# A change to a kernel

A Trainium2 kernel in Tile for eight cores. Each change is traced through the code before it is run; then its result is given, and at the end why.

## The inputs

From the reference program:

~~~python
kernel_name = 'mk_xattn_ffn_d1_seqx_r4_4e5ba6'
~~~

The reference program's inputs, by name, type and shape, before any split over the cores:

~~~text
x: bfloat16 [8, 112, 256]
ctx_768: bfloat16 [8, 375, 192]
L0_xattn_Wq: bfloat16 [256, 256]
L0_xattn_bq: bfloat16 [256]
L0_xattn_Wk: bfloat16 [192, 256]
L0_xattn_bk: bfloat16 [256]
L0_xattn_Wv: bfloat16 [192, 256]
L0_xattn_bv: bfloat16 [256]
L0_xattn_Wo: bfloat16 [256, 256]
L0_xattn_bo: bfloat16 [256]
L0_ffn_W_exp: bfloat16 [256, 1024]
L0_ffn_b_exp: bfloat16 [1024]
L0_ffn_up_weights: bfloat16 [10, 512, 2, 2]
L0_ffn_up_bias: bfloat16 [1024]
L0_ffn_down_weights: bfloat16 [10, 512, 2, 2]
L0_ffn_W_con: bfloat16 [1024, 256]
L0_ffn_b_con: bfloat16 [256]
L0_ffn_down_bias: bfloat16 [256]
~~~

## The kernel

This version passes the check below.

~~~python
import numpy as np
import ml_dtypes
import concourse.bass as bass
from concourse import masks, mybir
BF = mybir.dt.bfloat16
F32 = mybir.dt.float32
ALU = mybir.AluOpType
ACTF = mybir.ActivationFunctionType
T, D, S, CK, H, DH = 112, 256, 375, 192, 16, 16
KP, NCH = 125, 3
I32 = mybir.dt.int32
ET = mybir.EngineType
LENG = [ET.PE, ET.Activation, ET.DVE]
ENGS = {ET.PE, ET.Activation, ET.DVE, ET.Pool, ET.SP}
ALLC = ("core_a", "core_b", "hbm")
def input_shard_spec():
    return {
        "x": (ALLC, None, None),
        "ctx_768": (ALLC, None, None),
        "L0_ffn_W_exp": (None, ALLC),
        "L0_ffn_b_exp": (ALLC,),
        "L0_ffn_up_bias": (ALLC,),
    }
def _block_consts():
    c = np.zeros((128, 7 * 128 + 127), np.float32)
    b, r = np.arange(128)[:, None] // 64, np.arange(128)[:, None] % 64
    i = np.arange(128)[None, :]
    for s in range(7):
        c[:, 128 * s : 128 * s + 128] = ((i >> (s + 1)) == (r >> s)) & (((i >> s) & 1) == b)
        n = 1 << s
        c[:, 896 + n - 1 : 896 + 2 * n - 1] = (r % n) == np.arange(n)[None, :]
    return c.astype(ml_dtypes.bfloat16)
def _sel_consts():
    c = np.zeros((8, 24, 4, 28), np.float32)
    for core in range(8):
        k0, k1, k2 = core & 1, (core >> 1) & 1, core >> 2
        for i0 in range(2):
            c[core, 8 + 2 * k1 + k0, 2 * k2 + i0, i0] = 1
            c[core, 12 + 2 * k2 + k1, 2 * i0 + k0, 14 + i0] = 1
            for i1 in range(2):
                c[core, 4 + 2 * i0 + k0, 2 * k1 + i1, 2 + 2 * i1 + i0] = 1
                c[core, 12 + 4 + 2 * k2 + i0, 2 * i1 + k1, 14 + 2 + 2 * i1 + i0] = 1
                for i2 in range(2):
                    c[core, 2 * i0 + i1, 2 * k0 + i2, 6 + 4 * i2 + 2 * i1 + i0] = 1
                    c[core, 12 + 8 + 2 * i1 + i0, 2 * i2 + k2, 14 + 6 + 4 * i2 + 2 * i1 + i0] = 1
    return c.reshape(8 * 24, 112).astype(ml_dtypes.bfloat16)
SAFE = 72.0
def kernel(tc, ins, outs):
    nc = tc.nc
    out = outs[0]
    V, A, G, PE, SP = nc.vector, nc.scalar, nc.gpsimd, nc.tensor, nc.sync
    consts = _block_consts()
    ctab = nc.inline_tensor(np.ascontiguousarray(consts[:, 0:896]), name="ctab")
    dtab = nc.inline_tensor(np.ascontiguousarray(consts[:, 896:]), name="dtab")
    stab = nc.inline_tensor(_sel_consts(), name="stab")
    with (
        tc.sbuf_pool(name="sb", bufs=1) as sb,
        tc.psum_pool(name="ps", bufs=2) as psS,
        tc.psum_pool(name="po", bufs=1) as psO,
        tc.psum_pool(name="pm", bufs=2) as psM,
        tc.psum_pool(name="pf", bufs=1) as psF,
    ):
        def pm(shape, dt=F32):
            return psM.tile(shape, dt, name="pm")
        def pf(shape, dt=F32):
            return psF.tile(shape, dt, name="pf")
        def psc_tile(p=128):
            return psS.tile([p, 2, 512], F32, name="psc")
        def st(shape, dt, name):
            return sb.tile(shape, dt, name=name)
        x_sb = st([T, D], BF, "x_sb")
        ctx_sb = st([KP, NCH, CK], BF, "ctx_sb")
        cst = st([128, 896], BF, "cst")
        dlt = st([128, 127], BF, "dlt")
        sel = st([24, 112], BF, "sel")
        wq = st([128, 2, D], BF, "wq")
        wk = st([96, 2, D], BF, "wk")
        wv = st([96, 2, D], BF, "wv")
        wo = st([128, 2, D], BF, "wo")
        bcol = [st([128, 2], BF, f"bcol{i}") for i in range(2)]
        b32 = [st([128, 2], F32, f"b32{i}") for i in range(2)]
        bvb = st([KP, D], BF, "bvb")
        bxb = st([T, 3, D], BF, "bxb")
        xb = st([T, D], F32, "xb")
        bcd = st([T, D], F32, "bcd")
        x1c = st([T, D], F32, "x1c")
        wex = st([128, 2, 128], BF, "wex")
        wexT = st([128, 257], BF, "wexT")
        wco = st([128, 8, D], BF, "wco")
        upb = st([1, 128], BF, "upb")
        w789r = st([24, 512], BF, "w789r")
        wrow = st([14, 256], BF, "wrow")
        idt = st([128, 128], BF, "idt")
        hmask = st([128, 4], BF, "hmask")
        vaug = st([KP, NCH, H, 17], BF, "vaug")
        zer = st([128, 512], BF, "zer")
        dummy = st([1, 2], F32, "dummy")
        epst = st([T, 1], F32, "epst")
        hm8 = st([128, 8], BF, "hm8")
        absb = st([128, 2], BF, "absb")
        kmax = [st([128, 1], F32, f"kmax{i}") for i in range(2)]
        qmax = [st([128, 1], BF, f"qmax{i}") for i in range(2)]
        hk = [st([128, 8], BF, f"hk{i}") for i in range(2)]
        bmax = [st([KP, 1], F32, f"bmax{i}") for i in range(2)]
        shf = [st([KP, 1], F32, f"shf{i}") for i in range(2)]
        epsd = st([1, H, 17], BF, "epsd")
        ones1 = st([1, T], BF, "ones1")
        flag = st([1, 1], I32, "flag")
        ident = idt[:]
        ws = (ins["L0_ffn_up_weights"], ins["L0_ffn_down_weights"])
        g_s = st([128, 257], BF, "g_s")
        g_r = st([128, 8, 257], BF, "g_r")
        u_s = st([128, 2, 128], BF, "u_s")
        u_r = st([128, 2, 8, 128], BF, "u_r")
        b_s = st([1, 128], BF, "b_s")
        b_r = st([8, 128], BF, "b_r")
        d_s = st([128, D], BF, "d_s")
        d_r = st([128, 8, D], BF, "d_r")
        y_s = st([T, D], BF, "y_s")
        y_r = st([T, 8, D], BF, "y_r")
        kT = [st([128, KP * NCH], BF, f"kT{i}") for i in range(2)]
        qb = st([128, 2, 4, T], BF, "qb")
        ctxT = st([96, 2, KP * NCH], BF, "ctxT")
        xnT = st([128, 2, T], BF, "xnT")
        attn = st([T, H, DH], BF, "attn")
        rden = st([T, H], F32, "rden")
        attnT = st([128, 2, T], BF, "attnT")
        x1 = st([T, D], F32, "x1")
        xn2T = st([128, 2, T], BF, "xn2T")
        gT = st([128, 8, T], BF, "gT")
        def col(i):
            return ins[i].rearrange("(k p) -> p k", k=2)
        def lnorm(src, name, after_stats=None):
            sta = st([T, 6], F32, name + "st")
            mv = st([T, 2], F32, name + "mv")
            sd = st([T, 1], F32, name + "sd")
            rs = st([T, 1], F32, name + "rs")
            o = st([T, D], BF, name + "o")
            V.bn_stats(out=sta[:], in_=src)
            V.bn_aggr(out=mv[:], in_=sta[:])
            A.activation(sd[:], mv[:, 1:2], ACTF.Sqrt, bias=epst[:])
            if after_stats:
                after_stats()
            V.reciprocal(rs[:], sd[:])
            V.tensor_scalar(out=o[:], in0=src, scalar1=mv[:, 0:1], scalar2=rs[:], op0=ALU.subtract, op1=ALU.mult)
            return o
        cctx = tc.collective(
            replica_groups=[list(range(8))],
            shared_outs=[g_r[:], u_r[:], b_r[:], d_r[:], y_r[:]],
            sems=5,
        )
        with tc.manual_schedule(engines=ENGS), cctx as cc:
            def rowb(n, p):
                return ins[n].rearrange("(o n) -> o n", o=1).to_broadcast([p, D])
            A.dma_start(out=x_sb[:], in_=ins["x"][0])
            SP.dma_start(out=ctx_sb[:], in_=ins["ctx_768"][0].rearrange("(p c) d -> p c d", c=NCH))
            A.dma_start(out=wk[:], in_=ins["L0_xattn_Wk"].rearrange("(k p) n -> p k n", k=2))
            A.dma_start(out=wq[:], in_=ins["L0_xattn_Wq"].rearrange("(k p) n -> p k n", k=2))
            masks.make_identity(nc, idt[:])
            G.dma_start(out=bcol[1][:], in_=col("L0_xattn_bk"))
            G.dma_start(out=bcol[0][:], in_=col("L0_xattn_bq"))
            G.memset(ones1[:], 1.0)
            G.memset(epsd[:], 0.0)
            G.memset(epsd[:, :, 16:17], 1e-30)
            pid = SP.partition_id()
            for m in range(2):
                SP.dma_start(out=wrow[7 * m : 7 * m + 7, :], in_=ws[m][0:7, bass.ds(pid * 64, 64)].rearrange("s r a b -> s (r a b)"))
            SP.dma_start(out=dlt[:], in_=dtab[:, :])
            SP.dma_start(out=cst[:], in_=ctab[:, :])
            for m in range(2):
                SP.dma_start(out=w789r[12 * m : 12 * m + 12, :], in_=ws[m][7:10].rearrange("s (q p) a b -> (s q) (p a b)", q=4))
            SP.dma_start(out=sel[:], in_=stab[bass.ds(pid * 24, 24), :])
            SP.dma_start(out=wv[:], in_=ins["L0_xattn_Wv"].rearrange("(k p) n -> p k n", k=2))
            SP.dma_start(out=bvb[:], in_=rowb("L0_xattn_bv", KP))
            SP.dma_start(out=wex[:], in_=ins["L0_ffn_W_exp"].rearrange("(k p) n -> p k n", k=2))
            SP.dma_start(out=wexT[:, 256:257], in_=ins["L0_ffn_b_exp"].rearrange("(p o) -> p o", o=1))
            SP.dma_start(out=wo[:], in_=ins["L0_xattn_Wo"].rearrange("(k p) n -> p k n", k=2))
            SP.dma_start(out=wco[:], in_=ins["L0_ffn_W_con"].rearrange("(g p) c -> p g c", g=8))
            for i, n in enumerate(("L0_xattn_bo", "L0_ffn_b_con", "L0_ffn_down_bias")):
                SP.dma_start(out=bxb[:, i], in_=rowb(n, T))
            SP.dma_start(out=upb[:], in_=ins["L0_ffn_up_bias"].rearrange("(o n) -> o n", o=1))
            V.memset(zer[:], 0.0)
            V.memset(dummy[:], 1.0)
            V.memset(epst[:], 1e-5)
            def fill(n, out):
                for _ in range(n):
                    PE.matmul(out[:, 0:512], zer[:, 0 : out.shape[0]], zer[:], start=True, stop=True)
            A.activation(dummy[:, 1:2], dummy[:, 0:1], ACTF.Sqrt)
            V.tensor_reduce(out=hmask[:], in_=idt[:].rearrange("p (s h e) -> p h s e", s=2, h=4), axis=mybir.AxisListType.XY, op=ALU.max)
            V.memset(vaug[:, :, :, 16:17], 1.0)
            V.tensor_reduce(out=hm8[:], in_=idt[:].rearrange("p (h e) -> p h e", e=16), axis=mybir.AxisListType.X, op=ALU.max)
            V.tensor_single_scalar(out=hm8[:], in_=hm8[:], scalar=-0.25, op=ALU.mult)
            def ctx_t():
                pcs = [pm([96, NCH, 128], BF), pf([96, NCH, 128], BF)]
                for k in range(2):
                    for c in range(NCH):
                        PE.transpose(pcs[k][:, c, 0:KP], ctx_sb[:, c, 96 * k : 96 * k + 96], ident[:KP, :KP])
                ctv = ctxT[:].rearrange("p k (c n) -> p k c n", c=NCH)
                return ctv, pcs
            def kproj(g, pk, k):
                PE.matmul(pk, wk[:, k, 128 * g : 128 * g + 128], ctxT[:, k], start=(k == 0), stop=(k == 1))
            def kevac(g, pk):
                V.tensor_scalar(out=kT[g][:], in0=pk, scalar1=b32[1][:, g : g + 1], scalar2=None, op0=ALU.add)
            def qproj(g, pq):
                for k in range(2):
                    PE.matmul(pq[:], wq[:, k, 128 * g : 128 * g + 128], xnT[:, k], start=(k == 0), stop=(k == 1))
            def qevac(g, pq):
                V.scalar_tensor_tensor(
                    out=qb[:, g],
                    in0=pq[:].unsqueeze(1).to_broadcast([128, 4, T]),
                    scalar=b32[0][:, g : g + 1],
                    in1=hmask[:].unsqueeze(2).to_broadcast([128, 4, T]),
                    op0=ALU.add,
                    op1=ALU.mult,
                )
            def kbound(i):
                V.tensor_reduce(out=kmax[i][:], in_=kT[i][:], axis=mybir.AxisListType.X, op=ALU.max, apply_absolute_value=True)
            def khead(i):
                V.tensor_scalar(out=hk[i][:], in0=hm8[:], scalar1=kmax[i][:], scalar2=None, op0=ALU.mult)
            def qbound(g, pq):
                V.tensor_reduce(out=qmax[g][:], in_=pq[:], axis=mybir.AxisListType.X, op=ALU.max, apply_absolute_value=True)
            def bound(g, pb):
                PE.matmul(pb, qmax[g][:].to_broadcast([128, KP]), hk[g][:], start=True, stop=False)
                PE.matmul(pb, absb[:, g : g + 1].to_broadcast([128, KP]), hk[g][:], start=False, stop=True)
            def shift(i, pb):
                V.tensor_reduce(out=bmax[i][:], in_=pb, axis=mybir.AxisListType.X, op=ALU.min)
                V.tensor_scalar(out=shf[i][:], in0=bmax[i][:], scalar1=SAFE, scalar2=0.0, op0=ALU.add, op1=ALU.min)
            def vproj(c, pv):
                for k in range(2):
                    PE.matmul(pv, ctxT[:, k, KP * c : KP * c + KP], wv[:, k], start=(k == 0), stop=(k == 1))
            def vevac(c, pv):
                V.tensor_tensor(
                    out=vaug[:, c, :, 0:16],
                    in0=pv.rearrange("p (h d) -> p h d", h=H),
                    in1=bvb[:].rearrange("p (h d) -> p h d", h=H),
                    op=ALU.add,
                )
            pe, ps = {}, {}
            def scores(g, c):
                psc = psc_tile(KP)
                for q in range(2):
                    PE.matmul(
                        psc[:, q, 0:448],
                        kT[g][64 * q : 64 * q + 64, KP * c : KP * c + KP],
                        qb[64 * q : 64 * q + 64, g],
                        start=True,
                        stop=True,
                    )
                ps[g, c] = psc
            def exps(g, c):
                psc = ps[g, c]
                pexp = st([KP, 8, T], BF, f"pexp{g}{c}")
                A.activation(pexp[:].rearrange("p (q h) t -> p q (h t)", q=2), psc[:, :, 0:448], ACTF.Exp, bias=shf[g][:], scale=0.25)
                pe[g, c] = pexp
            def pvmm(g, c, po):
                for h in range(8):
                    PE.matmul(po[:, 8 * g + h], pe[g, c][:, h], vaug[:, c, 8 * g + h], start=False, stop=(g == 1 and c == 2 and h == 7))
            def norm(po):
                V.reciprocal(rden[:], po[:, :, 16])
                V.tensor_tensor(out=attn[:], in0=po[:, :, 0:16], in1=rden[:].unsqueeze(2).to_broadcast([T, H, 16]), op=ALU.mult)
                pa = pm([128, 2, T], BF)
                for g in range(2):
                    PE.transpose(pa[:, g], attn[:, 8 * g : 8 * g + 8].rearrange("p h d -> p (h d)"), ident[:T, :T])
                V.tensor_copy(attnT[:], pa[:])
            wsel = st([128, 2, 2, 7], BF, "wsel")
            wexp = st([128, 508], BF, "wexp")
            c78 = st([128, 2, 2, 2], F32, "c78")
            call = st([128, 2, 2, 4], F32, "call")
            c7s = st([128, 2, 14], F32, "c7s")
            dc = st([128, 2, 8, 128], BF, "dc")
            ta = st([128, 2, 64], F32, "ta")
            tb = st([128, 2, 64], F32, "tb")
            mfull = st([128, 2, 128], BF, "mfull")
            mdT = st([128, 128], BF, "mdT")
            xs = st([128, 256], BF, "xs")
            def pick():
                pw = pf([128, 2, 14])
                for a in range(2):
                    for b in range(2):
                        PE.matmul(
                            pw[64 * b : 64 * b + 64, a],
                            wrow[:].rearrange("s (r e) -> s r e", e=4)[:, :, 2 * a + b],
                            idt[0:14, 0:14],
                            start=(a == 0),
                            stop=(a == 1),
                        )
                V.tensor_copy(wsel[:].rearrange("p a m s -> p a (m s)"), pw[:])
            def expand():
                for s in range(7):
                    n = 1 << s
                    G.tensor_tensor(
                        out=wexp[:, 4 * n - 4 : 8 * n - 4].rearrange("p (m a q) -> p m a q", m=2, a=2),
                        in0=wsel[:, :, :, s].rearrange("p a m -> p m a").unsqueeze(3).to_broadcast([128, 2, 2, n]),
                        in1=dlt[:, n - 1 : 2 * n - 1].unsqueeze(1).unsqueeze(1).to_broadcast([128, 2, 2, n]),
                        op=ALU.mult,
                    )
            def compose(mid, between):
                pfs = pf([128, 508])
                for s in range(7):
                    n = 1 << s
                    seg = slice(4 * n - 4, 8 * n - 4)
                    PE.matmul(pfs[:, seg], cst[:, 128 * s : 128 * s + 128], wexp[:, seg], start=(s == 0), stop=(s == 6))
                mid()
                V.tensor_copy(ta[:, :, 0:2], pfs[:, 0:4].rearrange("p (m a) -> p m a", m=2))
                cur, nxt = ta, tb
                between = dict(between)
                for s in range(1, 7):
                    if s in between:
                        between[s]()
                    n = 1 << s
                    dst = mfull if s == 6 else nxt
                    V.tensor_tensor(
                        out=dst[:, :, 0 : 2 * n].rearrange("p m (a q) -> p m a q", a=2),
                        in0=cur[:, :, 0:n].unsqueeze(2).to_broadcast([128, 2, 2, n]),
                        in1=pfs[:, 4 * n - 4 : 8 * n - 4].rearrange("p (m a q) -> p m a q", m=2, a=2),
                        op=ALU.mult,
                    )
                    cur, nxt = nxt, cur
            def cross_mm():
                pcs = pf([128, 28])
                for e in range(4):
                    PE.matmul(pcs[:], w789r[:].rearrange("r (p e) -> r p e", e=4)[:, :, e], sel[:, 28 * e : 28 * e + 28], start=(e == 0), stop=(e == 3))
                return pcs
            def cross_evac(pcs):
                V.tensor_copy(c7s[:], pcs[:].rearrange("p (m v) -> p m v", m=2))
            def cross():
                G.tensor_tensor(
                    out=c78[:],
                    in0=c7s[:, :, 2:6].rearrange("p m (a g) -> p m a g", a=2),
                    in1=c7s[:, :, 0:2].unsqueeze(2).to_broadcast([128, 2, 2, 2]),
                    op=ALU.mult,
                )
                G.tensor_tensor(
                    out=call[:],
                    in0=c7s[:, :, 6:14].rearrange("p m (a g) -> p m a g", a=2),
                    in1=c78[:].rearrange("p m a g -> p m (a g)").unsqueeze(2).to_broadcast([128, 2, 2, 4]),
                    op=ALU.mult,
                )
            def diags_v(m):
                for g in range(8):
                    V.tensor_scalar(out=dc[:, m, g], in0=ident, scalar1=call[:].rearrange("p m a g -> p m (a g)")[:, m, g : g + 1], scalar2=None, op0=ALU.mult)
            def diags(m):
                G.tensor_tensor(
                    out=dc[:, m],
                    in0=ident.unsqueeze(1).to_broadcast([128, 8, 128]),
                    in1=call[:].rearrange("p m a g -> p m (a g)")[:, m].unsqueeze(2).to_broadcast([128, 8, 128]),
                    op=ALU.mult,
                )
            def wex_t():
                pw = pm([128, 2, 128], BF)
                for k in range(2):
                    PE.transpose(pw[:, k], wex[:, k], ident)
                V.tensor_copy(wexT[:, 0:256].rearrange("p (k n) -> p k n", k=2), pw[:])
            def gmap():
                pg = pf([128, 257])
                PE.matmul(pg[:], mfull[:, 0], wexT[:], start=True, stop=True)
                V.tensor_copy(g_s[:], pg[:])
            def ei(b):
                return 4 * (b & 1) + 2 * ((b >> 1) & 1) + (b >> 2)
            def pofill(n, start=False):
                for _ in range(n):
                    PE.matmul(po[:, 272:512], zer[:, 0:T], zer[:, 0:240], start=start, stop=start)
            psc0, psc1 = psc_tile(), psc_tile()
            fill(5, psc0[:, 0])
            ctv, pcs = ctx_t()
            fill(1, psc0[:, 1])
            G.tensor_copy(b32[1][:], bcol[1][:])
            G.tensor_copy(b32[0][:], bcol[0][:])
            xn = lnorm(x_sb[:], "ln1", lambda: V.tensor_copy(ctv[:, 0], pcs[0][:, :, 0:KP]))
            A.copy(ctv[:, 1], pcs[1][:, :, 0:KP])
            pk = pm([128, KP * NCH])
            px = pm([128, 2, T], BF)
            kproj(0, pk[:], 0)
            kproj(0, pk[:], 1)
            A.activation(kT[0][:], pk[:], ACTF.Identity, bias=b32[1][:, 0:1])
            A.activation(absb[:], b32[0][:], ACTF.Abs)
            A.activation(dummy[:, 1:2], kT[0][0:1, 0:1], ACTF.Exp)
            for k in range(2):
                PE.transpose(px[:, k], xn[:, 128 * k : 128 * k + 128], ident[:T, :T])
            V.tensor_copy(xnT[:], px[:])
            pick()
            expand()
            kbound(0)
            pk1 = psc1[:, 0, 0 : KP * NCH]
            pq = [pm([128, T]), pm([128, T])]
            fill(1, psc0[:, 1])
            qproj(0, pq[0])
            qbound(0, pq[0])
            khead(0)
            qevac(0, pq[0])
            kproj(1, pk1, 0)
            kproj(1, pk1, 1)
            A.activation(kT[1][:], pk1, ACTF.Identity, bias=b32[1][:, 1:2])
            qproj(1, pq[1])
            qs1 = st([128, T], BF, "qs1")
            A.activation(qs1[:], pq[1][:], ACTF.Identity, bias=b32[0][:, 1:2])
            fill(2, psc0[:, 1])
            pb = psO.tile([KP, 512], F32, name="po")
            bound(0, pb[:, 0:8])
            px7 = cross_mm()
            shift(0, pb[:, 0:8])
            scores(0, 0)
            exps(0, 0)
            scores(0, 1)
            exps(0, 1)
            pv = [None] * 3
            qbound(1, qs1)
            G.tensor_tensor(out=qb[:, 1], in0=qs1[:].unsqueeze(1).to_broadcast([128, 4, T]), in1=hmask[:].unsqueeze(2).to_broadcast([128, 4, T]), op=ALU.mult)
            pv[0] = pm([KP, D])
            vproj(0, pv[0][:])
            kbound(1)
            cross_evac(px7)
            khead(1)
            vevac(0, pv[0][:])
            cross()
            diags(1)
            diags(0)
            po = psO.tile([T, 512], F32, name="po")
            pov = po[:, 0:272].rearrange("p (h e) -> p h e", h=H)
            PE.matmul(po[:, 0:272], ones1[:], epsd[:].rearrange("o h e -> o (h e)"), start=True, stop=False)
            def mid():
                pb2 = pm([KP, 8])
                pv[1] = pm([KP, D])
                bound(1, pb2[:])
                shift(1, pb2[:])
                scores(0, 2)
                exps(0, 2)
                vproj(1, pv[1][:])
                vevac(1, pv[1][:])
                pvmm(0, 0, pov)
                scores(1, 0)
                exps(1, 0)
                V.tensor_scalar(out=flag[:], in0=shf[0][0:1, :], scalar1=shf[1][0:1, :], scalar2=0.0, op0=ALU.add, op1=ALU.is_lt)
                pv[2] = pm([KP, D])
                vproj(2, pv[2][:])
            compose(mid, {3: wex_t, 5: lambda: vevac(2, pv[2][:])})
            scores(1, 1)
            exps(1, 1)
            pvmm(0, 1, pov)
            pX = pm([128, 256])
            def xmm(lo, hi):
                for g in range(lo, hi):
                    PE.matmul(pX[:], dc[:, 1, g], wco[:, g], start=(g == 0), stop=(g == 7))
            scores(1, 2)
            exps(1, 2)
            A.activation(dummy[:, 1:2], pe[1, 2][0:1, 0, 0:1], ACTF.Sqrt)
            unsafe = nc.values_load(flag[0:1, 0:1], engines=LENG, min_val=0, max_val=1)
            xmm(0, 4)
            gmap()
            n = cc.remote_dma_broadcast_einops(g_r[:], g_s[:], remote_sem=cc.sems[0], repeat="R p f -> S p R f")
            pvmm(0, 2, pov)
            G.tensor_tensor(out=xb[:], in0=x_sb[:], in1=bxb[:, 0], op=ALU.add)
            G.tensor_tensor(out=bcd[:], in0=bxb[:, 1], in1=bxb[:, 2], op=ALU.add)
            pvmm(1, 0, pov)
            pvmm(1, 1, pov)
            pmt = pf([128, 128], BF)
            PE.transpose(pmt[:], mfull[:, 1], ident)
            V.tensor_copy(mdT[:], pmt[:])
            pvmm(1, 2, pov)
            xmm(4, 8)
            A.copy(xs[:], pX[:])
            V.reciprocal(rden[:], pov[:, :, 16])
            V.tensor_tensor(out=attn[:], in0=pov[:, :, 0:16], in1=rden[:].unsqueeze(2).to_broadcast([T, H, 16]), op=ALU.mult)
            cc.wait_inc(cc.sems[0], n, acquire=[g_r[:]])
            pus = psc_tile()
            fill(2, pus[:, 1])
            def usum(k):
                for r in range(8):
                    PE.matmul(pus[:, 0, 128 * k : 128 * k + 128], g_r[:, r, 128 * k : 128 * k + 128], dc[:, 0, ei(r)], start=(r == 0 and k == 0), stop=(r == 7 and k == 1))
            def attn_t():
                pa = pm([128, 2, T], BF)
                for g in range(2):
                    PE.transpose(pa[:, g], attn[:, 8 * g : 8 * g + 8].rearrange("p h d -> p (h d)"), ident[:T, :T])
                V.tensor_copy(attnT[:], pa[:])
            def oproj():
                px1 = pm([T, D])
                for q in range(2):
                    PE.matmul(px1[:], attnT[:, q], wo[:, q], start=(q == 0), stop=(q == 1))
                V.tensor_tensor(out=x1[:], in0=px1[:], in1=xb[:], op=ALU.add)
            def xn2_t(xn2):
                px2 = pm([128, 2, T], BF)
                for k in range(2):
                    PE.transpose(px2[:, k], xn2[:, 128 * k : 128 * k + 128], ident[:T, :T])
                V.tensor_copy(xn2T[:], px2[:])
            attn_t()
            pd = pf([128, 256])
            PE.matmul(pd[:], mdT[:], xs[:], start=True, stop=True)
            A.copy(d_s[:], pd[:])
            oproj()
            n3 = cc.remote_dma_broadcast_einops(d_r[:], d_s[:], remote_sem=cc.sems[3], repeat="R p f -> S p R f")
            usum(0)
            usum(1)
            pub = pf([1, 128])
            for r in range(8):
                PE.matmul(pub[:], g_r[:, r, 256:257], dc[:, 0, ei(r)], start=(r == 0), stop=(r == 7))
            A.copy(u_s[:].rearrange("p k f -> p (k f)"), pus[:, 0, 0:256])
            xn2 = lnorm(x1[:], "ln2", lambda: V.tensor_tensor(out=b_s[:], in0=pub[:], in1=upb[:], op=ALU.add))
            A.activation(dummy[:, 1:2], epst[0:1, :], ACTF.Gelu)
            n1 = cc.remote_dma_broadcast_einops(u_r[:], u_s[:], remote_sem=cc.sems[1], repeat="R p k f -> S p k R f")
            xn2_t(xn2)
            n2 = cc.remote_dma_broadcast_einops(b_r[:], b_s[:], remote_sem=cc.sems[2], repeat="R p f -> S (R p) f")
            G.tensor_tensor(out=x1c[:], in0=x1[:], in1=bcd[:], op=ALU.add)
            cc.wait_inc(cc.sems[2], n2, acquire=[b_r[:]])
            cc.wait_inc(cc.sems[1], n1, acquire=[u_r[:]])
            cc.wait_inc(cc.sems[3], n3, acquire=[d_r[:]])
            def bias_mm(phs):
                for hh in range(2):
                    PE.matmul(phs[hh][:, 0, 0:448], b_r[:], idt[0:8, 4 * hh : 4 * hh + 4].unsqueeze(2).to_broadcast([8, 4, T]), start=True, stop=False)
            def hidden(phs):
                for hh in range(2):
                    for g in range(4):
                        for k in range(2):
                            PE.matmul(phs[hh][:, 0, T * g : T * g + T], u_r[:, k, 4 * hh + g], xn2T[:, k], start=False, stop=(g == 3 and k == 1))
                    A.activation(gT[:, 4 * hh : 4 * hh + 4].rearrange("p g t -> p (g t)"), phs[hh][:, 0, 0:448], ACTF.Gelu)
            phs = [psc_tile(), psc_tile()]
            bias_mm(phs)
            py = psO.tile([T, 512], F32, name="po")
            fill(2, py)
            hidden(phs)
            with tc.If(unsafe > 0):
                sc = st([T, S], F32, "sc")
                mx = st([T, 1], F32, "mx")
                pr = st([T, S], BF, "pr")
                prT = st([KP, NCH, T], BF, "prT")
                rd1 = st([T, 1], F32, "rd1")
                for g in range(2):
                    for q in range(2):
                        for h in range(4):
                            hd = 8 * g + 4 * q + h
                            ps1 = pm([T, S])
                            PE.matmul(ps1[:], qb[64 * q : 64 * q + 64, g, h], kT[g][64 * q : 64 * q + 64], start=True, stop=True)
                            V.tensor_scalar(out=sc[:], in0=ps1[:], scalar1=0.25, scalar2=1e4, op0=ALU.mult, op1=ALU.min)
                            V.tensor_single_scalar(out=sc[:], in_=sc[:], scalar=-1e4, op=ALU.max)
                            V.tensor_reduce(out=mx[:], in_=sc[:], axis=mybir.AxisListType.X, op=ALU.max)
                            V.tensor_scalar(out=sc[:], in0=sc[:], scalar1=mx[:], scalar2=None, op0=ALU.subtract)
                            A.activation(pr[:], sc[:], ACTF.Exp)
                            pt1 = pf([KP, NCH, 128], BF)
                            for c in range(NCH):
                                PE.transpose(pt1[:, c, 0:T], pr[:, KP * c : KP * c + KP], ident[:T, :T])
                            V.tensor_copy(prT[:], pt1[:, :, 0:T])
                            po1 = pm([T, 17])
                            for c in range(NCH):
                                PE.matmul(po1[:], prT[:, c], vaug[:, c, hd], start=(c == 0), stop=(c == 2))
                            V.reciprocal(rd1[:], po1[:, 16:17])
                            V.tensor_scalar(out=attn[:, hd], in0=po1[:, 0:16], scalar1=rd1[:], scalar2=None, op0=ALU.mult)
                attn_t()
                oproj()
                xn2_t(lnorm(x1[:], "ln3"))
                V.tensor_tensor(out=x1c[:], in0=x1[:], in1=bcd[:], op=ALU.add)
                phs = [psc_tile(), psc_tile()]
                bias_mm(phs)
                hidden(phs)
            py = py[:, 0:D]
            for g in range(8):
                PE.matmul(py, gT[:, g], d_r[:, g], start=(g == 0), stop=(g == 7))
            V.tensor_tensor(out=y_s[:], in0=py, in1=x1c[:], op=ALU.add)
            n = cc.remote_dma_broadcast_einops(y_r[:], y_s[:], remote_sem=cc.sems[4], repeat="R p f -> S p R f")
            cc.wait_inc(cc.sems[4], n, acquire=[y_r[:]])
        SP.dma_start(out=out.rearrange("r p f -> p r f"), in_=y_r[:])
~~~

## The check

Each version is built for the chip and then run in the instruction-level simulator with its race detector on. The run must end, and the outputs must be finite and agree with the reference within bounds. A version can fail by a data race, a semaphore race, a deadlock, NaN or inf, wrong values, a read of memory that it has not written, or a refusal by the build. The simulator fills memory that was never written with NaN and refuses most reads of bytes that still belong to an earlier tile. Tile gives a tile its slot at its first write; tiles of one tag take their slots in the order in which the code first writes them, while other ready work may be reordered; a deadlock over slots is found when the kernel is built.

## Change 1, to the kernel above

~~~diff
--- before.py
+++ after.py
@@ -102,7 +102,9 @@
         qmax = [st([128, 1], BF, f"qmax{i}") for i in range(2)]
         hk = [st([128, 8], BF, f"hk{i}") for i in range(2)]
         bmax = [st([KP, 1], F32, f"bmax{i}") for i in range(2)]
-        shf = [st([KP, 1], F32, f"shf{i}") for i in range(2)]
+        shf = st([KP, 1], F32, "shf")
+        scl = st([1, 2], F32, "scl")
+        sreg = [A.alloc_register(f"sreg{i}") for i in range(2)]
         epsd = st([1, H, 17], BF, "epsd")
         ones1 = st([1, T], BF, "ones1")
         flag = st([1, 1], I32, "flag")
@@ -224,7 +226,9 @@
                 PE.matmul(pb, absb[:, g : g + 1].to_broadcast([128, KP]), hk[g][:], start=False, stop=True)
             def shift(i, pb):
                 V.tensor_reduce(out=bmax[i][:], in_=pb, axis=mybir.AxisListType.X, op=ALU.min)
-                V.tensor_scalar(out=shf[i][:], in0=bmax[i][:], scalar1=SAFE, scalar2=0.0, op0=ALU.add, op1=ALU.min)
+                if i == 0:
+                    V.tensor_scalar(out=shf[:], in0=bmax[i][:], scalar1=SAFE, scalar2=0.0, op0=ALU.add, op1=ALU.min)
+                V.tensor_scalar(out=scl[:, i : i + 1], in0=bmax[i][0:1, :], scalar1=-SAFE, scalar2=0.25, op0=ALU.is_ge, op1=ALU.mult)
             def vproj(c, pv):
                 for k in range(2):
                     PE.matmul(pv, ctxT[:, k, KP * c : KP * c + KP], wv[:, k], start=(k == 0), stop=(k == 1))
@@ -250,7 +254,11 @@
             def exps(g, c):
                 psc = ps[g, c]
                 pexp = st([KP, 8, T], BF, f"pexp{g}{c}")
-                A.activation(pexp[:].rearrange("p (q h) t -> p q (h t)", q=2), psc[:, :, 0:448], ACTF.Exp, bias=shf[g][:], scale=0.25)
+                src, dst = psc[:, :, 0:448], pexp[:].rearrange("p (q h) t -> p q (h t)", q=2)
+                if g == 0 and c == 0:
+                    A.activation(dst, src, ACTF.Exp, bias=shf[:], scale=0.25)
+                else:
+                    A.activation(dst, src, ACTF.Exp, scale=sreg[g])
                 pe[g, c] = pexp
             def pvmm(g, c, po):
                 for h in range(8):
@@ -401,6 +409,7 @@
             shift(0, pb[:, 0:8])
             scores(0, 0)
             exps(0, 0)
+            A.reg_load(sreg[0], scl[:, 0:1])
             scores(0, 1)
             exps(0, 1)
             pv = [None] * 3
@@ -419,18 +428,19 @@
             pov = po[:, 0:272].rearrange("p (h e) -> p h e", h=H)
             PE.matmul(po[:, 0:272], ones1[:], epsd[:].rearrange("o h e -> o (h e)"), start=True, stop=False)
             def mid():
+                scores(0, 2)
+                exps(0, 2)
                 pb2 = pm([KP, 8])
-                pv[1] = pm([KP, D])
                 bound(1, pb2[:])
                 shift(1, pb2[:])
-                scores(0, 2)
-                exps(0, 2)
+                A.reg_load(sreg[1], scl[:, 1:2])
+                pv[1] = pm([KP, D])
                 vproj(1, pv[1][:])
                 vevac(1, pv[1][:])
                 pvmm(0, 0, pov)
                 scores(1, 0)
                 exps(1, 0)
-                V.tensor_scalar(out=flag[:], in0=shf[0][0:1, :], scalar1=shf[1][0:1, :], scalar2=0.0, op0=ALU.add, op1=ALU.is_lt)
+                V.tensor_scalar(out=flag[:], in0=scl[:, 0:1], scalar1=scl[:, 1:2], scalar2=0.05, op0=ALU.mult, op1=ALU.is_lt)
                 pv[2] = pm([KP, D])
                 vproj(2, pv[2][:])
             compose(mid, {3: wex_t, 5: lambda: vevac(2, pv[2][:])})
~~~

### Trace

1. The hunks, in order.
   - Tiles: the two `shf` tiles become one `shf` [125,1] fp32. New are `scl` [1,2] fp32 and two Activation registers, `sreg[0]` and `sreg[1]`.
   - `shift(i)`: writes `shf` only for i=0. It also writes `scl[:, i]` from partition 0 of `bmax[i]`.
   - `exps`: (0,0) keeps the `shf` bias and `scale=0.25`. The other five use `scale=sreg[g]` and no bias.
   - After `exps(0, 0)`: `A.reg_load(sreg[0], scl[:, 0:1])`.
   - `mid`: `scores(0,2)` and `exps(0,2)` move to the front. `sreg[1]` is loaded after `shift(1)`. `pv[1] = pm(...)` moves below that. `flag` now reads both columns of `scl`.

2. Names and space. Can a removed name still be read? `shf[1]` was used by `exps(1, ...)` and by `flag`; both are rewritten. The fallback under `tc.If` computes its own `mx` and never touches `shf`. `exps(0,0)` uses `shf[:]`, a whole [125,1] tile matching the partition count of `dst`. SBUF growth is two floats against a removed tile, so no space sum is needed.

3. Arithmetic of `scl`. `op0=ALU.is_ge` with `scalar1=-SAFE` gives 1 where bmax ≥ -72, and `op1=ALU.mult` by 0.25 gives 0.25 or 0. Old and new agree when safe: `min(bmax + 72, 0)` is 0, so the old activation was exp(0.25·s + 0), and the new one is exp(0.25·s). Is partition 0 representative? `bound` broadcasts `qmax[g][:]` and the `absb` column over 125 stationary columns, so every row of `pb` has the same eight sums and every `bmax` row is equal. One scalar per group is enough.

4. The unsafe case. With scale 0 every later exponential is exp(0)=1, provided the scores are finite. Chunk 0 of group 0 keeps its shift, so it may be weighted differently from chunks 1 and 2. Can that wrong softmax reach the output? `flag` is scl0·scl1 < 0.05. Safe and safe gives 0.0625, so 0; any zero gives 0 < 0.05, so 1. That covers every case in which either group is unsafe, as the old test of shf0+shf1 < 0 did. The branch then rewrites all of `attn`, `x1`, `x1c`, `xn2T` and `gT` before `py` is formed. The denominators are positive before that, thanks to the ones and to the 1e-30 seed, so no NaN arises on the way. If group 0 is safe and group 1 is not, the same branch recomputes both. This closes.

5. Writers before readers. `scl[:, 0]` is written in `shift(0, pb[:, 0:8])`, which stands before `scores(0, 0)` and the first `reg_load`. `scl[:, 1]` is written by `shift(1, pb2[:])`, just before the second load. `flag` comes after both. The first user of `sreg[0]` is `exps(0, 1)`, after its load; (0,2) follows. The first user of `sreg[1]` is `exps(1, 0)` in `mid`, then (1,1) and (1,2). Each register is loaded once, so no queued activation can see a later value. No register is used before its load in the Activation stream, which `tc.manual_schedule(engines=ENGS)` lists.

6. Is the Vector write ordered with the register load? `reg_load` names `scl` as an access pattern, and Tile records accesses per instruction and emits the wait on the Vector write. Column 1 is written after column 0 is loaded; if they are tracked as one tile, this adds only a wait by Vector on the earlier Activation load, which itself waits only on `shift(0)`. No cycle.

7. Legality of the operands. The `tensor_scalar` for `scl` has one SBUF input at partition 0, immediate scalars and an fp32 output: legal. `flag` has a [1,1] input, a [1,1] pointer scalar of the same dtype and an int32 output, the kind of form used before. `scale=sreg[g]` is the open point: the register must hold the raw fp32 bits, 0x3E800000 for 0.25, and the instruction must take its scale from a register. `scl` is 4 bytes per element, so the width fits a raw load. The Trainium skill's ScalarE page gives scale and bias as immediates or per-partition pointer operands; it does not say whether a register can stand for the immediate. The builder's handling is not printed. Were the bits taken as an integer, about 1.05e9, the exponentials would overflow. Nothing printed shows such a conversion, and the consistent use (a float written, loaded as is, one shared scale) fits a raw-bit immediate. The point remains a risk, not a finding.

8. Slots of `pm` (two). First writes in order near the change: `pq[0]`, `pq[1]`, `pv[0]`, `pb2`, `pv[1]`, `pv[2]`. `pv[0]` takes `pq[0]`'s slot after `qevac(0)`; `pb2` takes `pq[1]`'s after the `qs1` activation; `pv[1]` takes `pv[0]`'s after `vevac(0)`; `pv[2]` takes `pb2`'s after the reduce in `shift(1)`. Moving the `pm` call for `pv[1]` leaves its first write in `vproj(1)`, still after `bound(1)`. The order is unchanged.

9. Slots of `psc` (two, each two banks). `psc0`, `psc1`, (0,0), (0,1), (0,2), (1,0). (0,2) needs (0,0) freed by `exps(0,0)`, which depends only on `shift(0)` and the scores. (1,0) needs (0,1) freed by `exps(0,1)`, which needs `sreg[0]`. No later work is needed for either.

10. Could the new queue order lock up? Tensor: pfs matmuls, scores(0,2), bound(1), vproj(1), pvmm(0,0), scores(1,0), vproj(2). Activation: exps(0,0), load 0, exps(0,1), exps(0,2), load 1, exps(1,0). Vector: khead(1), vevac(0), shift(1), vevac(1), flag, `ta` copy. Load 1 waits on shift(1), which waits on bound(1), which waits on khead(1) and qbound(1); `qbound(1, qs1)` needs an Activation result issued before exps(0,0). `scores(0,2)` stands before `bound(1)` on Tensor but needs only exps(0,0), which precedes load 1. There is no back edge. `pf`'s single slot is freed for `pfs` by `cross_evac(px7)`, and `po` takes `pb`'s slot after the reduce of `shift(0)`. This closes.

11. Neighbours. `values_load` of `flag` for PE, Activation and DVE still comes after its writer. The moved exponentials need only finished operands: `qb[:, 0]`, `kT[0]` and `sreg[0]`. `pvmm(0, 2, pov)` still reads `pe[0, 2]` long after.

12. Weighing. Values, ordering and slots all close. The riskiest new access is the register load of `scl` feeding `scale=sreg[g]`. Its ordering closes on `A.reg_load(sreg[1], scl[:, 1:2])` standing between `shift(1, pb2[:])` and `exps(1, 0)`. What remains is a refusal or misreading of a float register as the scale, which no printed line shows. The forecast is a pass, with a build refusal as the main alternative.

Verdict before the run: it passes the check (chance of passing: 70 in 100).

### Result

The version was refused by the build.

~~~text
AssertionError: regs_load/values_load source must be int, got in_.dtype = float32. HW TENSOR_LOAD bitcasts raw bytes into an untyped register; a float source would be bit-reinterpreted as int and is almost certainly a bug — tensor_copy to an int tile first.
~~~

## Why change 1 failed

Another version passed the same check. Against the failing version:

~~~diff
--- before.py
+++ after.py
@@ -45,6 +45,7 @@
                     c[core, 12 + 8 + 2 * i1 + i0, 2 * i2 + k2, 14 + 6 + 4 * i2 + 2 * i1 + i0] = 1
     return c.reshape(8 * 24, 112).astype(ml_dtypes.bfloat16)
 SAFE = 72.0
+QUARTER = float(0x3E800000)
 def kernel(tc, ins, outs):
     nc = tc.nc
     out = outs[0]
@@ -103,7 +104,7 @@
         hk = [st([128, 8], BF, f"hk{i}") for i in range(2)]
         bmax = [st([KP, 1], F32, f"bmax{i}") for i in range(2)]
         shf = st([KP, 1], F32, "shf")
-        scl = st([1, 2], F32, "scl")
+        scl = st([1, 2], I32, "scl")
         sreg = [A.alloc_register(f"sreg{i}") for i in range(2)]
         epsd = st([1, H, 17], BF, "epsd")
         ones1 = st([1, T], BF, "ones1")
@@ -228,7 +229,7 @@
                 V.tensor_reduce(out=bmax[i][:], in_=pb, axis=mybir.AxisListType.X, op=ALU.min)
                 if i == 0:
                     V.tensor_scalar(out=shf[:], in0=bmax[i][:], scalar1=SAFE, scalar2=0.0, op0=ALU.add, op1=ALU.min)
-                V.tensor_scalar(out=scl[:, i : i + 1], in0=bmax[i][0:1, :], scalar1=-SAFE, scalar2=0.25, op0=ALU.is_ge, op1=ALU.mult)
+                V.tensor_scalar(out=scl[:, i : i + 1], in0=bmax[i][0:1, :], scalar1=-SAFE, scalar2=QUARTER, op0=ALU.is_ge, op1=ALU.mult)
             def vproj(c, pv):
                 for k in range(2):
                     PE.matmul(pv, ctxT[:, k, KP * c : KP * c + KP], wv[:, k], start=(k == 0), stop=(k == 1))
@@ -440,7 +441,7 @@
                 pvmm(0, 0, pov)
                 scores(1, 0)
                 exps(1, 0)
-                V.tensor_scalar(out=flag[:], in0=scl[:, 0:1], scalar1=scl[:, 1:2], scalar2=0.05, op0=ALU.mult, op1=ALU.is_lt)
+                V.tensor_scalar(out=flag[:], in0=bmax[0][0:1, :], scalar1=bmax[1][0:1, :], scalar2=-SAFE, op0=ALU.min, op1=ALU.is_lt)
                 pv[2] = pm([KP, D])
                 vproj(2, pv[2][:])
             compose(mid, {3: wex_t, 5: lambda: vevac(2, pv[2][:])})
~~~

The change declares `scl = st([1, 2], F32, "scl")` and then issues `A.reg_load(sreg[0], scl[:, 0:1])`, and later `A.reg_load(sreg[1], scl[:, 1:2])`. The builder asserts that the source of a register load has an integer dtype. It sees `in_.dtype = float32` and stops the build, likely at the first of the two loads, since the message does not name one. The rule comes from the message: a register load copies raw bytes into an untyped register, and a float source is rejected as almost certainly a bug. The first kernel's only load of a tile into registers is `nc.values_load(flag[0:1, 0:1], ...)`, and `flag` is `I32`.

The repair makes `scl` an `I32` tile and sets `QUARTER = float(0x3E800000)`. 0x3E800000 is 1,048,576,000 = 125 · 2^23, exact in fp32. Multiplied by the 0 or 1 of `is_ge` and written as int32, it leaves the bit pattern of 0.25 or 0. The source is then truly an integer holding the wanted bits, so the assertion is met, not evaded.

`flag` was changed too, although by the arithmetic 0.05 would still separate the products of such integers, which are 0 or about 1.1e18. It now tests whether the smaller of the two `bmax` values is below `-SAFE`, the same condition.

On a chip. The build refuses this version, so no program exists and nothing reaches a chip.

The trace in hindsight. Step 7 went wrong. It said "`scl` is 4 bytes per element, so the width fits a raw load", checking width and never the dtype the load accepts. It then put its doubt on `scale=sreg[g]`, which the passing version keeps unchanged; the refusal falls on the load's source instead. The printed code held a clue: `flag = st([1, 1], I32, "flag")`, written by a Vector instruction and read by `values_load`, is the only tile loaded into registers, and it is integer, whereas `scl` is `F32`. That alone does not prove the rule; the builder's integer check does.

Step 12 named the build refusal as the main alternative and spoke of "a float register as the scale", which mixes the load's source dtype with the operand's form.

Step 2 makes no space sum: `shf[1]` goes and `scl` comes, and nothing turns on it. The flag arithmetic (0.0625 against 0.05), the slot orders and the queue order agree with the code; no run of the failing version shows them.

To carry over. When a change loads an SBUF value into an engine register, check that the source of the load has an integer dtype; a float constant meant for the register can be stored as its bit pattern in an integer tile, and other readers of that tile must then be checked against the new values.
